# A change to a kernel

A Trainium2 kernel in raw Bass. Each change is traced through the code before it is run; then its result is given, and at the end why.

## The inputs

From the reference program:

~~~python
kernel_name = 'mk_conv_preact_d2_conv_nchw256_75f7cd'
~~~

The reference program's inputs, by name, type and shape:

~~~text
x: float32 [4, 256, 64, 64]
L0_conv_Wq: float32 [32, 256]
L0_conv_bq: float32 [32]
L0_conv_Wk: float32 [32, 256]
L0_conv_bk: float32 [32]
L0_conv_Wv: float32 [256, 256]
L0_conv_bv: float32 [256]
L0_conv_gamma: float32 [1]
L1_conv_w1: float32 [32, 256]
L1_conv_b1: float32 [32]
L1_conv_g1: float32 [32]
L1_conv_be1: float32 [32]
L1_conv_m1: float32 [32]
L1_conv_v1: float32 [32]
L1_conv_w2: float32 [256, 528]
L1_conv_b2: float32 [256]
L1_conv_g2: float32 [256]
L1_conv_be2: float32 [256]
L1_conv_m2: float32 [256]
L1_conv_v2: float32 [256]
~~~

## The kernel

This version passes the check below. Parts that the changes do not touch are left out, as marked.

~~~python
from contextlib import ExitStack
import concourse.bass as bass
from concourse import mybir
B, C, HW = 4, 256, 4096
CK = C // 8
MID = 32
PAIRS = MID * (MID + 1) // 2
P = 128
CH = 512
NCH = HW // CH
NT = HW // P
QT = CH // P
H2 = C // P
GROUP = 8
REM = PAIRS - 4 * P
W2C = 4 * P + 96
GN_EPS = 1e-5
BN_EPS = 1e-5
GN_MAX = 182.0
TINY = 1e-30
F16_TOP = 2.0 ** 15
QK_TOP = 2.0 ** 14
M_ROWS = (2.0 ** 14, 2.0 ** 3)
LO = 2.0 ** 11
EXP_SHIFT = 8.0
SLOTS = 4
LEAD = 5
V_BQ, V_BK, V_BV, V_GAMMA, V_B1, V_G1, V_BE1, V_M1, V_V1 = 0, 1, 2, 4, 5, 6, 7, 8, 9
V_B2, V_G2, V_BE2, V_M2, V_V2, V_FROW, V_N = 10, 12, 14, 16, 18, 20, 21
def build(nc, x, wq, wk, wv, w1, w2, vec, ident, gmean, sel, out):
    f32, f16 = mybir.dt.float32, mybir.dt.float16
    ACT = mybir.ActivationFunctionType
    ALU = mybir.AluOpType
    AX = mybir.AxisListType.X
    ds = bass.ds
    ctx = ExitStack()
    with ctx:
        def sb(name, shape, dt):
            return ctx.enter_context(nc.sbuf_tensor(name, shape, dt))
        def sem(name):
            return ctx.enter_context(nc.semaphore(name))
        xa = sb("xa", [P, H2, HW], f32)
        xs = sb("xs", [P, H2, HW], f32)
        xh = sb("xh", [P, H2, HW], f16)
        xl = sb("xl", [P, H2, HW], f16)
        fst = sb("fst", [P, HW], f16)
        gst = sb("gst", [P, HW], f16)
        xn = sb("xn", [P, 2, H2, CH], f32)
        hth = sb("hth", [P, NT, C + 1], f16)
        htl = sb("htl", [P, NT, C], f16)
# ... lines 51 to 67 left out
        gve = [sb(f"gve{i}", [P, H2], f32) for i in range(2)]
        rstd = [sb(f"rstd{i}", [P, H2], f32) for i in range(2)]
        nbias = [sb(f"nbias{i}", [P, H2], f32) for i in range(2)]
        ht32 = htl[:].rearrange("p t c -> p (t c)").bitcast(f32)
        ht16 = htl[:].rearrange("p t c -> p (t c)")
# ... lines 73 to 98 left out
        exps = sb("exps", [P, 4], f32)
        carrier = sb("carrier", [P, 1], f32)
        spare = sb("spare", [P, 16], f32)
        bq = sb("bq", [96, 1], f32)
# ... lines 103 to 105 left out
        gbv = sb("gbv", [P, H2], f32)
        s1a = sb("s1a", [P, 1], f32)
        t1a = sb("t1a", [P, 1], f32)
        sc2 = sb("sc2", [P, H2], f32)
        t2 = sb("t2", [P, H2], f32)
        acc = [ctx.enter_context(nc.psum_tensor(f"acc{i}", [P, CH], f32)) for i in range(QT)]
        sps = [ctx.enter_context(nc.psum_tensor(f"sps{i}", [P, CH], f32)) for i in range(2)]
        tps = [ctx.enter_context(nc.psum_tensor(f"tps{i}", [P, CH], f32)) for i in range(2)]
# ... lines 114 to 117 left out
        set_dve = sem("set_dve")
        set_pool = sem("set_pool")
        set_pe = sem("set_pe")
        set_act = sem("set_act")
# ... lines 122 to 125 left out
        gn_pow = sem("gn_pow")
        gn_ok = sem("gn_ok")
        xh_ok = sem("xh_ok")
        xn_act, xn_dve = sem("xn_act"), sem("xn_dve")
        xl_ok = sem("xl_ok")
        f_mm, g_mm, h_mm = sem("f_mm"), sem("g_mm"), sem("h_mm")
        f_hi, g_hi, h_hi = sem("f_hi"), sem("g_hi"), sem("h_hi")
# ... lines 133 to 158 left out
            def __init__(self, eng, s, base=0):
                self.eng, self.s, self.base, self.n = eng, s, base, 0
            def __call__(self, ins):
                ins.then_inc(self.s, 1)
                self.n += 1
                self.eng.wait_ge(self.s, self.base + self.n)
        AHEAD = 3
        LAST_PIECES = [(t, NCH - 1) for t in range(QT)] + [(QT, NCH - 2), (QT, NCH - 1)]
        FIRST_LAST = (NCH - 1) * LEAD - 1
        NORM_AT = NCH - 4
        SPLITS = NT - QT + 1
        NLOADS = 9
        GN_STEPS = 6
        M_STEPS = 4
        xv = x.rearrange("b (h p) n -> b p h n", p=P)
        ov = out.rearrange("b (h p) n -> b p h n", p=P)
        R_BANK = [acc[1], acc[2], acc[3], tps[0], tps[1]]
        Y_BANK = acc[0]
        Z_BANK = sps
        (K_NQ, K_NK, K_PR, K_SUM, K_C2, K_A, K_BB, K_T, K_RS1, K_INV1, K_T1, K_YB, K_A2, K_AA, K_IA) = range(15)
        K_RV, K_RW, K_INV2, K_MX, K_U, K_W = 16, 18, 20, 22, 24, 26
        mark = {}
        def h_bank(c, k):
            return acc[2 * (c % 2) + k]
        @block.sync
        def _(sp):
# ... lines 185 to 187 left out
            for c in range(NCH):
                sp.dma_start(xa[:, :, c * CH:(c + 1) * CH], xv[0, :, :, c * CH:(c + 1) * CH]).then_inc(x_in[c], 16)
            def store(b, c):
                sp.wait_ge(res_ok, b * NCH + c + 1)
                sp.dma_start(ov[ds(b, 1), :, :, c * CH:(c + 1) * CH].rearrange("a p h n -> (a p) h n"),
                             og[:, c % 2]).then_inc(og_free[c % 2], 16)
            with sp.Fori(0, B - 1) as b:
                for c in range(NCH):
                    sp.wait_ge(x1_ok, 2 * (b * NCH + c + 1))
                    sp.dma_start(xa[:, :, c * CH:(c + 1) * CH],
                                 xv[ds(b + 1, 1), :, :, c * CH:(c + 1) * CH].rearrange("a p h n -> (a p) h n")
                                 ).then_inc(x_next, 16)
# ... lines 200 to 208 left out
        def _(dve):
            V = nc.vector
            s = Steps(dve, set_dve)
            def col(k, n=1, p=P):
                return sc[0:p, k:k + n]
            def vc(k, n=1, p=P):
                return vs[0:p, k:k + n]
            carried = [0]
            def carry_wait():
                carried[0] = (carried[0] + 1) % 16
                V.memset(spare[:, carried[0]:carried[0] + 1], 0.0)
            counted = [0]
            def first_stats():
                c, h = divmod(counted[0], H2)
                counted[0] += 1
                if h == 0:
                    dve.wait_ge(x_in[c], 16)
                ins = V.bn_stats(bst[0][:, h, c], xa[:, h, c * CH:(c + 1) * CH])
                if counted[0] == H2 * NCH:
                    ins.then_inc(st_ok, 1)
            def s2(ins):
                ins.then_inc(set_dve, 1)
                s.n += 1
                if counted[0] < H2 * NCH:
                    first_stats()
                dve.wait_ge(set_dve, s.n)
            def magnitude(o, v, least, step=s):
                step(V.scalar_tensor_tensor(o, v, -1.0, v, ALU.mult, ALU.max))
                step(V.tensor_scalar(o, o, least, None, ALU.add))
            s(V.memset(gst[96:P, :], 0.0))
            mark["zeros"] = s.n
            dve.wait_ge(w_in, 16 * NLOADS)
            dve.wait_ge(set_pool, 1)
            s(V.tensor_scalar(col(K_W), vc(V_V1), BN_EPS, None, ALU.add))
            s(V.tensor_scalar(col(K_W + 1, 2), vc(V_V2, 2), BN_EPS, None, ALU.add))
            mark["variances"] = s.n
            s(V.tensor_copy(idh[:], idn[:]))
            s(V.tensor_reduce(col(K_NQ, 1, 96), wqn[:], AX, ALU.add, apply_absolute_value=True))
            s(V.tensor_reduce(col(K_NK, 1, 96), wkn[:], AX, ALU.add, apply_absolute_value=True))
            magnitude(col(K_U, 2, 96), vc(V_BQ, 2, 96), TINY)
            s(V.tensor_tensor(col(K_NQ, 2, 96), col(K_NQ, 2, 96), col(K_U, 2, 96), ALU.add))
            s(V.tensor_tensor(col(K_PR, 1, 96), col(K_NQ, 1, 96), col(K_NK, 1, 96), ALU.mult))
            mark["bounds"] = s.n
            dve.wait_ge(set_pe, 1)
            s(V.tensor_scalar(esc[:], tps[1][:, 0:1], GN_MAX ** 2 / QK_TOP ** 2, None, ALU.mult))
            s(V.reciprocal(col(K_C2), esc[:]))
            s(V.reciprocal(col(K_BB, 1, 96), col(K_NQ, 1, 96)))
            s(V.scalar_tensor_tensor(col(K_T, 1, 96), col(K_NK, 1, 96), col(K_C2, 1, 96), col(K_BB, 1, 96),
                                     ALU.mult, ALU.mult))
            mark["ratio"] = s.n
            dve.wait_ge(set_pool, 3)
            s(V.reciprocal(col(K_T, 1, 96), col(K_A, 1, 96)))
            s(V.tensor_tensor(col(K_BB, 1, 96), col(K_T, 1, 96), col(K_C2, 1, 96), ALU.mult))
            s(V.tensor_scalar(wqn[:], wqn[:], col(K_A, 1, 96), None, ALU.mult))
            s(V.tensor_scalar(wkn[:], wkn[:], col(K_BB, 1, 96), None, ALU.mult))
            s(V.tensor_tensor(bq[:], vc(V_BQ, 1, 96), col(K_A, 1, 96), ALU.mult))
            s(V.tensor_tensor(bk[:], vc(V_BK, 1, 96), col(K_BB, 1, 96), ALU.mult))
            def moments(n, layer):
                g = Steps(dve, gn_dve, n * GN_STEPS)
                dve.wait_ge(st_ok, n + 1)
                carry_wait()
                for h in range(H2):
                    last = V.bn_aggr(bag[layer][:, h], bst[layer][:, h].rearrange("p c k -> p (c k)"))
                g(last)
                g(V.tensor_tensor(gmq[layer][:], bag[layer][:, :, 0], bag[layer][:, :, 0], ALU.mult))
                g(V.tensor_copy(gin[layer][:, :, 0], bag[layer][:, :, 0]))
                V.tensor_tensor(gin[layer][:, :, 1], bag[layer][:, :, 1], gmq[layer][:], ALU.add).then_inc(gn_in, 1)
            s(V.tensor_reduce(col(K_RV, 2), wvn, AX, ALU.add, apply_absolute_value=True))
            s(V.tensor_scalar(col(K_RV, 2), col(K_RV, 2), TINY, GN_MAX / F16_TOP, ALU.add, ALU.mult))
            s(V.reciprocal(col(K_RW, 2), col(K_RV, 2)))
            for h in range(H2):
                s(V.tensor_scalar(wvn[:, h], wvn[:, h], col(K_RW + h), None, ALU.mult))
            s(V.tensor_scalar(vout[:], col(K_RV, 2), vc(V_GAMMA), None, ALU.mult))
            s(V.tensor_scalar(gbv[:], vc(V_BV, 2), vc(V_GAMMA), None, ALU.mult))
            s(V.tensor_scalar(mw[:, 4], mw[:, 0], 0.0, col(K_C2), ALU.mult, ALU.add))
            s(V.tensor_scalar(mw[:, 4], mw[:, 4], EXP_SHIFT, None, ALU.mult))
            mark["scaled_qkv"] = s.n
            s2(V.tensor_reduce(col(K_MX, 2), w2n, AX, ALU.max, apply_absolute_value=True))
            s2(V.tensor_scalar(col(K_MX, 2), col(K_MX, 2), TINY, 2.0 ** -14, ALU.add, ALU.mult))
            s2(V.reciprocal(col(K_U, 2), col(K_MX, 2)))
            for h in range(H2):
                s2(V.tensor_scalar(w2n[:, h], w2n[:, h], col(K_U + h), None, ALU.mult))
            s2(V.tensor_reduce(col(K_RS1), w1n[:], AX, ALU.add, apply_absolute_value=True))
            s2(V.tensor_tensor(col(K_INV1), vc(V_G1), col(K_W), ALU.mult))
            s2(V.tensor_tensor(col(K_YB), col(K_RS1), col(K_INV1), ALU.mult))
            s2(V.tensor_scalar(col(K_RS1), col(K_RS1), TINY, 2.0 ** -7, ALU.add, ALU.mult))
            s2(V.reciprocal(col(K_U), col(K_RS1)))
            s2(V.tensor_scalar(w1n[:], w1n[:], col(K_U), None, ALU.mult))
            mark["scaled"] = s.n
            s2(V.tensor_tensor(col(K_T1), vc(V_B1), vc(V_M1), ALU.subtract))
            s2(V.scalar_tensor_tensor(col(K_T1), col(K_T1), col(K_INV1), vc(V_BE1), ALU.mult, ALU.add))
            magnitude(col(K_T), col(K_YB), 0.0, s2)
            s2(V.tensor_scalar(col(K_YB), col(K_T), GN_MAX, None, ALU.mult))
            magnitude(col(K_U), col(K_T1), 1e-15, s2)
            s2(V.tensor_tensor(col(K_YB), col(K_YB), col(K_U), ALU.add))
            s2(V.tensor_tensor(col(K_YB), col(K_YB), col(K_YB), ALU.mult))
            mark["squares"] = s.n
            dve.wait_ge(set_act, 1)
            V.tensor_tensor(wqT[:, 1], acc[0][:, 0:192].rearrange("p (h c) -> p h c", h=2), wqT[:, 0], ALU.subtract)
            V.tensor_tensor(wkT[:, 1], acc[1][:, 0:192].rearrange("p (h c) -> p h c", h=2), wkT[:, 0], ALU.subtract)
            s2(V.tensor_tensor(wvT[:, 1], acc[2][:].rearrange("p (h c) -> p h c", h=2), wvT[:, 0], ALU.subtract))
            mark["weights_qkv"] = s.n
            dve.wait_ge(set_pe, 4)
            s2(V.tensor_scalar(col(K_T), tps[1][:, 8:9], 1.0 / F16_TOP, None, ALU.mult))
            s2(V.reciprocal(col(K_A2), col(K_T)))
            mark["square"] = s.n
            s2(V.tensor_tensor(col(K_INV2, 2), vc(V_G2, 2), col(K_W + 1, 2), ALU.mult))
            s2(V.tensor_tensor(t2[:], vc(V_B2, 2), vc(V_M2, 2), ALU.subtract))
            s2(V.tensor_tensor(t2[:], t2[:], col(K_INV2, 2), ALU.mult))
            s2(V.tensor_tensor(t2[:], t2[:], vc(V_BE2, 2), ALU.add))
            s2(V.tensor_tensor(col(K_INV2, 2), col(K_INV2, 2), col(K_MX, 2), ALU.mult))
            while counted[0] < H2 * NCH:
                first_stats()
            moments(0, 0)
            dve.wait_ge(set_pool, 4)
            s2(V.tensor_tensor(col(K_T), col(K_AA), col(K_AA), ALU.mult))
            s2(V.reciprocal(col(K_IA), col(K_T)))
            s2(V.tensor_scalar(sc2[:], col(K_INV2, 2), col(K_IA), None, ALU.mult))
            s2(V.tensor_scalar(col(K_AA), col(K_AA), LO, None, ALU.mult))
            s2(V.tensor_tensor(col(K_T), col(K_INV1), col(K_RS1), ALU.mult))
            s2(V.tensor_tensor(s1a[:], col(K_T), col(K_AA), ALU.mult))
            s2(V.tensor_tensor(t1a[:], col(K_T1), col(K_AA), ALU.mult))
            def variance(n, layer):
                g = Steps(dve, gn_dve, n * GN_STEPS + 3)
                gs, gq, gv = gsb[layer], gmq[layer], gve[layer]
                dve.wait_ge(gn_pe, n + 1)
                g(V.tensor_copy(gs[:].rearrange("p h k -> p (h k)"), Y_BANK[:, 0:4]))
                g(V.tensor_tensor(gq[:], gs[:, :, 0], gs[:, :, 0], ALU.mult))
                g(V.tensor_tensor(gv[:], gs[:, :, 1], gq[:], ALU.subtract))
                V.tensor_scalar(gv[:], gv[:], 0.0, GN_EPS, ALU.max, ALU.add).then_inc(gn_var, 1)
            def bias(n, layer):
                dve.wait_ge(gn_pow, n + 1)
                V.scalar_tensor_tensor(nbias[layer][:], gsb[layer][:, :, 0], -1.0, rstd[layer][:], ALU.mult,
                                       ALU.mult).then_inc(gn_ok, 1)
            def normed(b, c):
                at = slice(c * CH, (c + 1) * CH)
                dve.wait_ge(xl_ok, (b * 2 + 1) * NCH + c + 1)
                for h in range(H2 if c < AHEAD else 1):
                    last = V.tensor_scalar(xn[:, c % 2, h], xs[:, h, at], rstd[1][:, h:h + 1], nbias[1][:, h:h + 1],
                                           ALU.mult, ALU.add)
                last.then_inc(xn_dve, 1)
            def query_low(n, c):
                at = slice(c * CH, (c + 1) * CH)
                dve.wait_ge(f_hi, n + 1)
                V.scalar_tensor_tensor(fst[64:96, at], sps[0][64:96, :], bq[64:96], fst[64:96, at],
                                       ALU.add, ALU.subtract).then_inc(f_lo, 1)
            def key_low(n, c):
                at = slice(c * CH, (c + 1) * CH)
                dve.wait_ge(g_hi, n + 1)
                V.scalar_tensor_tensor(gst[32:64, at], sps[1][32:64, :], bk[32:64], gst[32:64, at],
                                       ALU.add, ALU.subtract).then_inc(g_lo, 1)
            def value_low(n, c, k):
                dve.wait_ge(h_hi, 2 * n + k + 1)
                t = c * QT + 2 * k
                V.tensor_tensor(htl[:, t:t + 2], h_bank(c, k)[:].rearrange("p (t c) -> p t c", t=2),
                                hth[:, t:t + 2, 0:C], ALU.subtract).then_inc(h_lo, 1)
            def piece_max(n, tile, c, par):
                dve.wait_ge(t_mm, n + 1)
                V.reduce_max(mx[:, ds(tile, 1), c], tps[par][:], AX).then_inc(t_free, 1)
            def tile_max(n, tile, k):
                dve.wait_ge(t_free, n + 2)
                carry_wait()
                V.tensor_reduce(nm[:, k:k + 1], mx[:, ds(tile, 1)], AX, ALU.max, negate=True).then_inc(nm_ok, 1)
            def finish_block(n, J, half_):
                dve.wait_ge(o_mm, 2 * n + half_ + 1)
                at = ds(J * CH, CH)
                V.scalar_tensor_tensor(xs[:, half_, at], tps[1 - half_][:], vout[:, half_:half_ + 1],
                                       xa[:, half_, at], ALU.mult, ALU.add).then_inc(x1_ok, 1)
            def stats(n, J, half_):
                dve.wait_ge(x1_ok, 2 * n + half_ + 1)
                return V.bn_stats(bst[1][:, half_, ds(J, 1)].rearrange("p a k -> p (a k)"), xs[:, half_, ds(J * CH, CH)])
            def next_stats(b, c, h):
                dve.wait_ge(x_next, 16 * (b * NCH + c + 1))
                return V.bn_stats(bst[0][:, h, ds(c, 1)].rearrange("p a k -> p (a k)"), xa[:, h, ds(c * CH, CH)])
            def divide(b, J):
                n = b * NCH + J
                for j in range(QT):
                    if j + 1 < QT:
                        dve.wait_ge(acc_mm, n * (QT - 1) + j + 1)
                    else:
                        dve.wait_ge(p_free, SLOTS + (n + 1) * NT)
                    V.reciprocal(rinv[:, j:j + 1], acc[j][:, C:C + 1]).then_inc(rinv_ok, 1)
                for j in (2, 3):
                    dve.wait_ge(rinv_ok, n * QT + j + 1)
                    V.tensor_scalar(ot[:, j], acc[j][:, 0:C], rinv[:, j:j + 1], None, ALU.mult).then_inc(ot_dve, 1)
            def group(b, J, q, maxima=True, pending=True, finish=False, closing=False):
                k = J * QT + q
                T = b * (NT * NCH) + J * NT + q * 8
                N = b * (NT * NCH) + (k + LEAD) * 8
                for u in range(8):
                    dve.wait_ge(p32_ok, T + u + 1)
                    V.tensor_tensor(pl[:, u % SLOTS], p32[:, u % SLOTS], ph[:, u % SLOTS],
                                    ALU.subtract).then_inc(pl_ok, 1)
                    if closing and u == 7:
                        divide(b, J)
                    if u == 0 and pending:
                        piece_max(N - 1, k + LEAD - 1, 7, 1)
                        tile_max(N, k + LEAD - 1, (q + LEAD - 1) % QT)
                    if finish and u in (1, 2):
                        if u == 1:
                            dve.wait_ge(bv_ok, b + 1)
                        finish_block(b * NCH + J - 1, J - 1, u - 1)
                    if finish and u in (2, 3):
                        stats(b * NCH + J - 1, J - 1, u - 2)
                    if finish and u in (6, 7):
                        next_stats(b, J - 1, u - 6)
                    if maxima and u:
                        piece_max(N + u - 1, k + LEAD, u - 1, (u - 1) % 2)
            def products(n, g, par):
                rows = P if g < 4 else 96
                dve.wait_ge(sel_mm, 5 * n + g + 1)
                dve.wait_ge(y_ok, n + 1)
                V.tensor_tensor(pb[0:rows, g], ybig[0:rows, par], R_BANK[g][0:rows, :],
                                ALU.mult).then_inc(pb_ok, 1)
            def product_low(n, g):
                dve.wait_ge(qh_ok, 5 * n + g + 1)
                if g < 4:
                    V.scalar_tensor_tensor(ql[g], qh[g], -LO, pb[:, g], ALU.mult,
                                           ALU.add).then_inc(ql_ok, 1)
                else:
                    V.scalar_tensor_tensor(qh[g][64:96, :], qh[g][64:96, :], -LO, pb[64:96, g], ALU.mult,
                                           ALU.add).then_inc(ql_ok, 1)
            def y_low(n, par):
                dve.wait_ge(yh_ok, n + 1)
                V.scalar_tensor_tensor(yst[32:64, par], yst[32:64, par], -LO, ybig[32:64, par], ALU.mult,
                                       ALU.add).then_inc(yl_ok, 1)
            variance(0, 0)
            dve.wait_ge(set_act, 2)
            V.tensor_tensor(w1T[:, 1], acc[3][:, 0:256].rearrange("p (h c) -> p h c", h=2), w1T[:, 0], ALU.subtract)
            V.tensor_tensor(w2T[:, 1, 0:2], sps[0][:].rearrange("p (g c) -> p g c", g=2), w2T[:, 0, 0:2], ALU.subtract)
            V.tensor_tensor(w2T[:, 1, 2:4], sps[1][:].rearrange("p (g c) -> p g c", g=2), w2T[:, 0, 2:4], ALU.subtract)
            s(V.tensor_tensor(w2r[32:64, :], tps[0][32:64, 0:C], w2r[32:64, :], ALU.subtract))
            mark["weights"] = s.n
            bias(0, 0)
            with dve.Fori(0, B) as b:
                for c in range(NCH):
                    n = b * NCH + c
                    def early(t, c=c):
                        if c and t < LEAD:
                            i = (c - 1) * LEAD + t
                            piece_max(b * (NT * NCH) + i, t, c - 1, i % 2)
                    early(0)
                    query_low(n, c)
                    early(1)
                    key_low(n, c)
                    if c < NCH - 1:
                        value_low(n, c, 0)
                    early(2)
                    if c < NCH - 1:
                        value_low(n, c, 1)
                    early(3)
                    if c < NCH - 1:
                        early(4)
                for i, (t, c) in enumerate(LAST_PIECES):
                    i += FIRST_LAST
                    piece_max(b * (NT * NCH) + i, t, c, i % 2)
                    if (t, c) == (QT - 1, NCH - 1):
                        dve.wait_ge(t_free, b * (NT * NCH) + i + 1 + 2)
# ... lines 467 to 471 left out
                    dve.wait_ge(m_rows, b * NT + t - QT + 1)
                    tile_max(b * (NT * NCH) + NCH * LEAD, t, t % QT)
                group(b, 0, 0, pending=False)
                with dve.Fori(0, NCH - 2) as J:
                    for q in (1, 2, 3):
                        group(b, J, q, closing=(q == 3))
                    group(b, J + 1, 0, finish=True)
                for q in (1, 2, 3):
                    group(b, NCH - 2, q, maxima=(q < 3), closing=(q == 3))
                group(b, NCH - 1, 0, maxima=False, pending=False, finish=True)
                for q in (1, 2, 3):
                    group(b, NCH - 1, q, maxima=False, pending=False, closing=(q == 3))
                for h in range(H2):
                    finish_block(b * NCH + NCH - 1, NCH - 1, h)
                for h in range(H2):
                    last = stats(b * NCH + NCH - 1, NCH - 1, h)
                last.then_inc(st_ok, 1)
                moments(b * 2 + 1, 1)
                variance(b * 2 + 1, 1)
                bias(b * 2 + 1, 1)
                dve.wait_ge(gn_ok, b * 2 + 2)
                normed(b, 0)
                dve.wait_ge(xn_dve, b * NCH + 1)
                dve.wait_ge(xh_ok, b * (2 * NCH) + NCH + 1)
                for h in range(H2):
                    last = V.tensor_tensor(xl[:, h, 0:CH], xn[:, 0, h], xh[:, h, 0:CH], ALU.subtract)
                last.then_inc(xl_ok, 1)
                for c in range(1, AHEAD):
                    normed(b, c)
                y_low(b * NCH, 0)
                products(b * NCH, 0, 0)
                products(b * NCH, 1, 0)
                for c in range(NCH):
                    n = b * NCH + c
                    more = c + 1 < NCH
                    product_low(n, 0)
                    products(n, 2, c % 2)
                    product_low(n, 1)
                    products(n, 3, c % 2)
                    if more:
                        y_low(n + 1, (c + 1) % 2)
                    product_low(n, 2)
                    products(n, 4, c % 2)
                    if c == NORM_AT + 1:
                        bias(b * 2 + 2, 0)
                    product_low(n, 3)
                    if more:
                        products(n + 1, 0, (c + 1) % 2)
                    product_low(n, 4)
                    if more:
                        products(n + 1, 1, (c + 1) % 2)
                    if c + AHEAD < NCH:
                        normed(b, c + AHEAD)
                    if c == 0:
                        for h in range(H2):
                            last = next_stats(b, NCH - 1, h)
                        last.then_inc(st_ok, 1)
                    if c == 1:
                        moments(b * 2 + 2, 0)
                    if c == NORM_AT:
                        variance(b * 2 + 2, 0)
        @block.gpsimd
        def _(pool):
            nc.gpsimd.memset(exps[:, 0:3], -0.5).then_inc(xl_ok, 2)
            nc.gpsimd.memset(exps[:, 3:4], 0.5).then_inc(t_free, 2)
            nc.gpsimd.memset(mrow[:, 0:1], 0.0).then_inc(p_free, SLOTS)
            nc.gpsimd.memset(mrow[:, 1:2], 0.0).then_inc(ot_act, 2)
            nc.gpsimd.memset(ones[:, 0:P // 4], 1.0).then_inc(ot_dve, 2)
            nc.gpsimd.memset(mrow[:, 2:QT], 0.0).then_inc(m_ok, QT)
            nc.gpsimd.memset(hth[:, :, C:C + 1], 1.0).then_inc(og_free[0], 16)
            nc.gpsimd.memset(ones[:, P // 4:P // 2], 1.0).then_inc(og_free[1], 16)
            for i in range(2):
                nc.gpsimd.memset(mw[:, i], M_ROWS[i])
                nc.gpsimd.memset(mw[:, 2 + i], 1 / M_ROWS[i])
            nc.gpsimd.memset(ones[:, P // 2:], 1.0).then_inc(set_pool, 1)
            pool.wait_ge(set_pool, 1)
            pool.wait_ge(set_dve, mark["variances"])
            nc.gpsimd.tensor_tensor(sc[:, K_W:K_W + 3], sc[:, K_W:K_W + 3], exps[:, 0:3],
                                    ALU.pow).then_inc(set_pool, 1)
            pool.wait_ge(set_dve, mark["ratio"])
            nc.gpsimd.tensor_tensor(sc[0:96, K_A:K_A + 1], sc[0:96, K_T:K_T + 1], exps[0:96, 3:4],
                                    ALU.pow).then_inc(set_pool, 1)
            pool.wait_ge(set_dve, mark["square"])
            nc.gpsimd.tensor_tensor(sc[:, K_AA:K_AA + 1], sc[:, K_A2:K_A2 + 1], exps[:, 3:4],
                                    ALU.pow).then_inc(set_pool, 1)
            def power(n, layer):
                pool.wait_ge(gn_var, n)
                nc.gpsimd.tensor_tensor(rstd[layer][:], gve[layer][:], exps[:, 0:2], ALU.pow).then_inc(gn_pow, 1)
            def low(b, layer, c):
                at = slice(c * CH, (c + 1) * CH)
                pool.wait_ge(xh_ok, (b * 2 + layer) * NCH + c + 1)
                pool.wait_ge(xn_dve if layer else xn_act, b * NCH + c + 1)
                for h in range(H2):
                    last = nc.gpsimd.tensor_tensor(xl[:, h, at], xn[:, c % 2, h], xh[:, h, at], ALU.subtract)
                last.then_inc(xl_ok, 1)
            def split_max(n, k, splits):
                pool.wait_ge(nm_ok, n + 1)
                pool.wait_ge(m_ok, n + 1)
                wide = k.stop - k.start
                step = Steps(pool, m_pool, splits * M_STEPS)
                tt = nc.gpsimd.tensor_tensor
                def wt(i):
                    return mw[:, i, 0:wide]
                step(tt(r3[:, k], nm[:, k], wt(4), ALU.add))
                step(tt(mrow[:, k, 96], r3[:, k], wt(2), ALU.mult))
                step(tt(r2[:, k], mrow[:, k, 96], wt(0), ALU.mult))
                step(tt(r1[:, k], r3[:, k], r2[:, k], ALU.subtract))
                tt(mrow[:, k, 97], r1[:, k], wt(3), ALU.mult).then_inc(m_rows, wide)
            def residual(b, c):
                pool.wait_ge(z_ok, 2 * (b * NCH + c + 1))
                pool.wait_ge(og_free[c % 2], 16 * (b * (NCH // 2) + c // 2 + 1))
                for h in range(H2):
                    last = nc.gpsimd.tensor_tensor(og[:, c % 2, h], xs[:, h, c * CH:(c + 1) * CH],
                                                   zt[:, c % 2, h], ALU.add)
                last.then_inc(res_ok, 1)
            power(1, 0)
            for c in range(AHEAD):
                low(0, 0, c)
            with pool.Fori(0, B) as b:
                for c in range(AHEAD, NCH):
                    low(b, 0, c)
                pool.wait_ge(xh_ok, b * (2 * NCH) + NCH)
                pool.wait_ge(xn_act, b * NCH + NCH)
                nc.gpsimd.tensor_tensor(carrier[:], exps[:, 0:1], exps[:, 0:1], ALU.mult)
                for h in range(H2):
                    last = nc.gpsimd.tensor_scalar(xa[:, h], xa[:, h], 1.0, gbv[:, h:h + 1], ALU.mult, ALU.add)
                last.then_inc(bv_ok, 1)
                split_max(b * NT + QT - 1, slice(0, QT), b * SPLITS)
                with pool.Fori(1, NT // QT) as jj:
                    for u in range(QT):
                        split_max(b * NT + jj * QT + u, slice(u, u + 1), b * SPLITS + 1 - QT + jj * QT + u)
                power(b * 2 + 2, 1)
                pool.wait_ge(xl_ok, b * (2 * NCH) + NCH + 3)
                for c in range(1, AHEAD):
                    low(b, 1, c)
                for c in range(NCH):
                    if c + AHEAD < NCH:
                        low(b, 1, c + AHEAD)
                    if c == NORM_AT:
                        power(b * 2 + 3, 0)
# ... lines 612 to 618 left out
        def _(act):
            A = nc.scalar.activation
            act.wait_ge(set_pool, 1)
            act.wait_ge(set_dve, mark["zeros"])
            act.wait_ge(w_in, 16 * NLOADS)
# ... lines 624 to 633 left out
            act.wait_ge(set_act, 2)
            A(w2T[:, 2], w2T[:, 0], ACT.Copy, scale=1.0 / LO)
            A(w2r[64:96, :], w2r[64:96, :], ACT.Copy, scale=1.0 / LO).then_inc(set_act, 1)
            def high(b, layer, c, h):
                last = A(xh[:, h, c * CH:(c + 1) * CH], (xs if layer else xa)[:, h, c * CH:(c + 1) * CH],
                         ACT.Identity, bias=nbias[layer][:, h:h + 1], scale=rstd[layer][:, h:h + 1])
                if h == H2 - 1:
                    last.then_inc(xh_ok, 1)
            def normed(b, c, h):
                if h == 0:
                    act.wait_ge(xl_ok, b * (2 * NCH) + c + 1)
                last = A(xn[:, c % 2, h], xa[:, h, c * CH:(c + 1) * CH], ACT.Identity,
                         bias=nbias[0][:, h:h + 1], scale=rstd[0][:, h:h + 1])
                if h == H2 - 1:
                    last.then_inc(xn_act, 1)
            def norm(b, c):
                for h in range(H2):
                    high(b, 0, c, h)
                for h in range(H2):
                    normed(b, c, h)
            def project_high(n, c):
                at = slice(c * CH, (c + 1) * CH)
                act.wait_ge(f_mm, n + 1)
                A(fst[0:96, at], sps[0][0:96, :], ACT.Identity, bias=bq[:]).then_inc(f_hi, 1)
                act.wait_ge(g_mm, n + 1)
                A(gst[0:96, at], sps[1][0:96, :], ACT.Identity, bias=bk[:]).then_inc(g_hi, 1)
                for k in range(2):
                    act.wait_ge(h_mm, 2 * n + k + 1)
                    t = c * QT + 2 * k
                    A(hth[:, t:t + 2, 0:C], h_bank(c, k)[:].rearrange("p (t c) -> p t c", t=2),
                      ACT.Copy).then_inc(h_hi, 1)
            def divide(b, J):
                for j in (0, 1):
                    act.wait_ge(rinv_ok, (b * NCH + J) * QT + j + 1)
                    A(ot[:, j], acc[j][:, 0:C], ACT.Copy, scale=rinv[:, j:j + 1]).then_inc(ot_act, 1)
            def group(b, J, q, rows=True, finish=False):
                k = J * QT + q
                T = b * (NT * NCH) + J * NT + q * 8
                for u in range(8):
                    act.wait_ge(s_mm, T + u + 1)
                    act.wait_ge(p_free, T + u + 1)
                    A(ph[:, u % SLOTS], sps[u % 2][:], ACT.Exp, scale=esc[:]).then_inc(ph_ok, 1)
                    A(p32[:, u % SLOTS], sps[u % 2][:], ACT.Exp, scale=esc[:]).then_inc(p32_ok, 1)
                    if finish and u == 1:
                        divide(b, J - 1)
                    if rows and u == 4:
                        act.wait_ge(m_mm, b * NT + k + LEAD)
                        A(gst[96:98, ds((k + LEAD - 1) * P, P)], tps[0][96:98, 0:P], ACT.Copy).then_inc(m_ok, 1)
            def y_out(n, par):
                act.wait_ge(y_mm, n + 1)
                A(ybig[:, par], Y_BANK[:], ACT.Relu, bias=t1a[:], scale=s1a[:]).then_inc(y_ok, 1)
            def y_high(n, par):
                act.wait_ge(y_ok, n + 1)
                A(yst[:, par], ybig[0:64, par], ACT.Copy, scale=1.0 / LO).then_inc(yh_ok, 1)
            def z_out(n, c):
                for h in range(H2):
                    act.wait_ge(z_mm, 2 * n + h + 1)
                    if c >= 2:
                        act.wait_ge(res_ok, n - 1)
                    A(zt[:, c % 2, h], Z_BANK[h][:], ACT.Relu, bias=t2[:, h:h + 1],
                      scale=sc2[:, h:h + 1]).then_inc(z_ok, 1)
            def product_high(n, g):
                rows = P if g < 4 else 96
                act.wait_ge(pb_ok, 5 * n + g + 1)
                A(qh[g][0:rows, :], pb[0:rows, g], ACT.Copy, scale=1.0 / LO).then_inc(qh_ok, 1)
            act.wait_ge(gn_ok, 1)
            for c in range(AHEAD):
                norm(0, c)
            with act.Fori(0, B) as b:
                for c in range(NCH):
                    if c + AHEAD < NCH:
                        norm(b, c + AHEAD)
                    project_high(b * NCH + c, c)
                act.wait_ge(m_mm, b * NT + QT)
                A(gst[96:98, 0:CH], tps[0][96:98, :], ACT.Copy).then_inc(m_ok, QT)
                group(b, 0, 0)
                with act.Fori(0, NCH - 2) as J:
                    for q in (1, 2, 3):
                        group(b, J, q)
                    group(b, J + 1, 0, finish=True)
                for q in (1, 2, 3):
                    group(b, NCH - 2, q)
                group(b, NCH - 1, 0, rows=False, finish=True)
                for q in (1, 2, 3):
                    group(b, NCH - 1, q, rows=False)
                divide(b, NCH - 1)
                act.wait_ge(gn_ok, 2 * b + 2)
                for c in range(AHEAD - 1):
                    for h in range(H2):
                        high(b, 1, c, h)
                y_out(b * NCH, 0)
                y_high(b * NCH, 0)
                for h in range(H2):
                    high(b, 1, AHEAD - 1, h)
                product_high(b * NCH, 0)
                for c in range(NCH):
# ... lines 730 to 738 left out
                    product_high(n, 2)
                    if c + AHEAD < NCH:
                        act.wait_ge(xl_ok, (b * 2 + 1) * NCH + c + AHEAD + 1)
                        A(xn[:, (c + AHEAD) % 2, 1], xs[:, 1, (c + AHEAD) * CH:(c + AHEAD + 1) * CH], ACT.Identity,
                          bias=nbias[1][:, 1:2], scale=rstd[1][:, 1:2])
                        high(b, 1, c + AHEAD, 0)
                    if c == NORM_AT + 1:
                        act.wait_ge(gn_ok, 2 * b + 3)
                        high(b + 1, 0, 0, 0)
                        high(b + 1, 0, 0, 1)
                    if c == NORM_AT + 2:
                        high(b + 1, 0, 1, 0)
                        high(b + 1, 0, 1, 1)
                    product_high(n, 3)
                    if c + AHEAD < NCH:
                        high(b, 1, c + AHEAD, 1)
                    if c in (NORM_AT + 1, NORM_AT + 2):
                        normed(b + 1, c - NORM_AT - 1, 0)
                        normed(b + 1, c - NORM_AT - 1, 1)
                    product_high(n, 4)
                    if more:
                        product_high(n + 1, 0)
                z_out(b * NCH + NCH - 1, NCH - 1)
                norm(b + 1, 2)
        @block.tensor
        def _(pe):
            mm = nc.tensor.matmul
            pe.wait_ge(w_in, 16 * NLOADS)
            pe.wait_ge(set_pool, 1)
            pe.wait_ge(set_dve, mark["bounds"])
            mm(tps[1][:, 0:1], ones[0:CK, :], sc[0:CK, K_PR:K_PR + 1], start=True, stop=True).then_inc(set_pe, 1)
# ... lines 770 to 790 left out
            def three(out, wT, at, cols):
                for i in range(H2):
                    for w, v in ((0, xh), (0, xl), (1, xh)):
                        last = mm(out, wT[:, w, i, cols], v[:, i, at], start=(i == 0 and w == 0 and v is xh),
                                  stop=(i == H2 - 1 and w == 1))
                return last
            def moments(n, layer):
                pe.wait_ge(gn_in, n + 1)
                mm(Y_BANK[:, 0:4], gm[:], gin[layer][:].rearrange("p h k -> p (h k)"), start=True,
                   stop=True).then_inc(gn_pe, 1)
            def queries(b, c):
                n = b * NCH + c
                pe.wait_ge(xl_ok, b * (2 * NCH) + c + 3)
                if c:
                    pe.wait_ge(f_lo, n)
                three(sps[0][0:96, :], wqT, slice(c * CH, (c + 1) * CH), slice(0, 96)).then_inc(f_mm, 1)
            def keys(b, c):
                n = b * NCH + c
                if c:
                    pe.wait_ge(g_lo, n)
                three(sps[1][0:96, :], wkT, slice(c * CH, (c + 1) * CH), slice(0, 96)).then_inc(g_mm, 1)
            def values(b, c, k):
                n = b * NCH + c
                if c >= 2:
                    pe.wait_ge(h_lo, 2 * (n - 2) + k + 1)
                for e in range(2):
                    t = (c * QT + 2 * k + e) * P
                    for i in range(H2):
                        for w, v in ((0, xh), (1, xh), (0, xl)):
                            last = mm(h_bank(c, k)[:, e * C:(e + 1) * C], v[:, i, t:t + P], wvT[:, w, i],
                                      start=(i == 0 and w == 0 and v is xh), stop=(i == H2 - 1 and v is xl))
                last.then_inc(h_mm, 1)
            def piece(n, tile, c, par):
                pe.wait_ge(t_free, n + 1)
                mm(tps[par][:], gst[0:96, ds(tile * P, P)], fst[0:96, c * CH:(c + 1) * CH], start=True,
                   stop=True).then_inc(t_mm, 1)
            def scores(T, tile, J, par, first=False):
                if not first:
                    pe.wait_ge(p32_ok, T - 1)
                mm(sps[par][:], fst[:, tile * P:(tile + 1) * P], gst[:, ds(J * CH, CH)], start=True,
                   stop=True).then_inc(s_mm, 1)
            def transposed(n, h):
                pe.wait_ge(ot_act, 2 * (n + 2))
                pe.wait_ge(ot_dve, 2 * (n + 2))
                for j in range(QT):
                    last = tr(tps[1 - h][:, j * P:(j + 1) * P], ot[:, j, h * P:(h + 1) * P], idn[:])
                last.then_inc(o_mm, 1)
            def group(b, J, q, maxima=True, rows=True, finish=False, end=False):
                k = J * QT + q
                T = b * (NT * NCH) + J * NT + q * 8
                N = b * (NT * NCH) + (k + LEAD) * 8
                for u in range(8):
                    t = q * 8 + u
                    if t + 2 < NT:
                        scores(T + u + 2, t + 2, J, u % 2)
                    elif not end:
                        if t + 2 == NT:
                            pe.wait_ge(m_ok, b * NT + (J + 2) * QT + QT)
                        scores(T + u + 2, t + 2 - NT, J + 1, u % 2)
                    if rows and u == 4:
                        tile = k + LEAD - 1
                        if maxima:
                            pe.wait_ge(t_free, N + u + 1)
                        pe.wait_ge(m_rows, b * NT + tile + 1)
                        mm(tps[0][:, 0:P], mrow[:, (q + LEAD - 1) % QT], idh[:], start=True,
                           stop=True).then_inc(m_mm, 1)
                    if finish and u in (1, 2):
                        n = b * NCH + J - 1
                        if maxima:
                            pe.wait_ge(t_free, N + u + 1)
                        transposed(n, u - 1)
                    slot = u % SLOTS
                    pe.wait_ge(ph_ok, T + u + 1)
                    for j in range(QT):
                        if t == 0:
                            pe.wait_ge(ot_act if j < 2 else ot_dve, (b * NCH + J) * 2 + j % 2 + 1)
                        w = ph[:, slot, j * P:(j + 1) * P]
                        mm(acc[j][:, 0:C + 1], w, hth[:, t], start=(t == 0), stop=False)
                        mm(acc[j][:, 0:C], w, htl[:, t], start=False, stop=False)
                    if rows and u == 4:
                        pe.wait_ge(m_ok, b * NT + tile + 1 + QT)
                    if finish and u in (1, 2):
                        pe.wait_ge(x1_ok, 2 * n + u)
                    if maxima:
                        piece(N + u, k + LEAD, u, u % 2)
                    pe.wait_ge(pl_ok, T + u + 1)
                    for j in range(QT):
                        last = mm(acc[j][:, 0:C + 1], pl[:, slot, j * P:(j + 1) * P], hth[:, t], start=False,
                                  stop=(t == NT - 1))
                        if t == NT - 1 and j + 1 < QT:
                            last.then_inc(acc_mm, 1)
                    last.then_inc(p_free, 1)
            def project_y(b, c):
                n = b * NCH + c
                pe.wait_ge(xl_ok, b * (2 * NCH) + NCH + c + 3)
                pe.wait_ge(y_ok, n)
                three(Y_BANK[:], w1T, slice(c * CH, (c + 1) * CH), slice(0, P)).then_inc(y_mm, 1)
            def project_first_y(b):
                pe.wait_ge(xh_ok, b * (2 * NCH) + NCH + 1)
                for i in range(H2):
                    for w in range(2):
                        mm(Y_BANK[:], w1T[:, w, i], xh[:, i, 0:CH], start=(i == 0 and w == 0), stop=False)
                pe.wait_ge(xl_ok, b * (2 * NCH) + NCH + 3)
                mm(Y_BANK[:], w1T[:, 0, 0], xl[:, 0, 0:CH], start=False, stop=False)
                mm(Y_BANK[:], w1T[:, 0, 1], xl[:, 1, 0:CH], start=False, stop=True).then_inc(y_mm, 1)
            def select(par, g):
                cols = slice(g * P, min((g + 1) * P, W2C))
                rows = P if g < 4 else 96
                mm(R_BANK[g][0:rows, :], selh[:, cols], yst[:, par], start=True, stop=True).then_inc(sel_mm, 1)
# ... lines 900 to 904 left out
                    def early(t, c=c):
                        if c and t < LEAD:
                            if t == 0:
                                pe.wait_ge(f_lo, b * NCH + c)
                                pe.wait_ge(g_lo, b * NCH + c)
                            if t == QT and c == 1:
                                pe.wait_ge(g_lo, b * NCH + 2)
                            i = (c - 1) * LEAD + t
                            piece(b * (NT * NCH) + i, t, c - 1, i % 2)
# ... lines 914 to 1001 left out
def kernel(x, L0_conv_Wq, L0_conv_bq, L0_conv_Wk, L0_conv_bk, L0_conv_Wv, L0_conv_bv, L0_conv_gamma,
# ... lines 1003 to 1009 left out
    def column(i, c):
        lo, hi = sorted((c, (c + i) % MID))
        return base[hi - lo] + lo
# ... lines 1013 to 1017 left out
    for i in range(MID // 2):
        for c in range(MID):
            sel[(c + i) % MID, i * MID + c] = 1
            sel[MID + (c + i) % MID, i * MID + c] = 1 / LO
    for r in range(3):
        at = 4 * P + r * 32
        w2p[:, at:at + REM] = np.asarray(L1_conv_w2)[:, rest]
        for c in range(REM):
            sel[(c + MID // 2) % MID, at + c] = 1
            sel[MID + (c + MID // 2) % MID, at + c] = 1 / LO
    vec = np.zeros((P, V_N), f)
    for k, v in ((V_BQ, L0_conv_bq), (V_BK, L0_conv_bk)):
        vec[:96, k] = np.tile(np.asarray(v), 3)
    vec[:, V_GAMMA] = np.asarray(L0_conv_gamma)[0]
    for k, v in ((V_B1, L1_conv_b1), (V_G1, L1_conv_g1), (V_BE1, L1_conv_be1), (V_M1, L1_conv_m1),
                 (V_V1, L1_conv_v1)):
        vec[:, k] = np.tile(np.asarray(v), 4)
# ... lines 1035 to 1038 left out
    arrays = {
        "x": np.ascontiguousarray(np.asarray(x).reshape(B, C, HW)),
        "wq": np.tile(np.asarray(L0_conv_Wq), (3, 1)),
        "wk": np.tile(np.asarray(L0_conv_Wk), (3, 1)),
        "wv": np.ascontiguousarray(np.asarray(L0_conv_Wv).reshape(H2, P, C).transpose(1, 0, 2)),
        "w1": np.tile(np.asarray(L1_conv_w1), (4, 1)),
# ... lines 1045 to 1051 left out
    args = [nc.dram_tensor(k, a.shape, mybir.dt.from_np(a.dtype), kind="ExternalInput").ap()
            for k, a in arrays.items()]
    args.append(nc.dram_tensor("out", (B, C, HW), mybir.dt.float32, kind="ExternalOutput").ap())
# ... lines 1055 to 1058 left out
~~~

## The check

Each version is built for the chip and then run in the instruction-level simulator with its race detector on. The run must end, and the outputs must be finite and agree with the reference within bounds. A version can fail by a data race, a semaphore race, a deadlock, NaN or inf, wrong values, a read of memory that it has not written, or a refusal by the build. The simulator fills memory that was never written with NaN and refuses most reads of bytes that still belong to an earlier tile.

## Change 1, to the kernel above

~~~diff
--- before.py
+++ after.py
@@ -320,14 +320,6 @@
             while counted[0] < H2 * NCH:
                 first_stats()
             moments(0, 0)
-            dve.wait_ge(set_pool, 4)
-            s2(V.tensor_tensor(col(K_T), col(K_AA), col(K_AA), ALU.mult))
-            s2(V.reciprocal(col(K_IA), col(K_T)))
-            s2(V.tensor_scalar(sc2[:], col(K_INV2, 2), col(K_IA), None, ALU.mult))
-            s2(V.tensor_scalar(col(K_AA), col(K_AA), LO, None, ALU.mult))
-            s2(V.tensor_tensor(col(K_T), col(K_INV1), col(K_RS1), ALU.mult))
-            s2(V.tensor_tensor(s1a[:], col(K_T), col(K_AA), ALU.mult))
-            s2(V.tensor_tensor(t1a[:], col(K_T1), col(K_AA), ALU.mult))
             def variance(n, layer):
                 g = Steps(dve, gn_dve, n * GN_STEPS + 3)
                 gs, gq, gv = gsb[layer], gmq[layer], gve[layer]
@@ -347,6 +339,11 @@
                     last = V.tensor_scalar(xn[:, c % 2, h], xs[:, h, at], rstd[1][:, h:h + 1], nbias[1][:, h:h + 1],
                                            ALU.mult, ALU.add)
                 last.then_inc(xn_dve, 1)
+            def first_low(b, layer):
+                dve.wait_ge(xh_ok, b * (2 * NCH) + layer * NCH + 1)
+                for h in range(H2):
+                    last = V.tensor_tensor(xl[:, h, 0:CH], xn[:, 0, h], xh[:, h, 0:CH], ALU.subtract)
+                last.then_inc(xl_ok, 1)
             def query_low(n, c):
                 at = slice(c * CH, (c + 1) * CH)
                 dve.wait_ge(f_hi, n + 1)
@@ -440,6 +437,20 @@
             s(V.tensor_tensor(w2r[32:64, :], tps[0][32:64, 0:C], w2r[32:64, :], ALU.subtract))
             mark["weights"] = s.n
             bias(0, 0)
+            dve.wait_ge(gn_ok, 1)
+            for h in range(H2):
+                last = V.tensor_scalar(xn[:, 0, h], xa[:, h, 0:CH], rstd[0][:, h:h + 1], nbias[0][:, h:h + 1],
+                                       ALU.mult, ALU.add)
+            s(last)
+            first_low(0, 0)
+            dve.wait_ge(set_pool, 4)
+            s(V.tensor_tensor(col(K_T), col(K_AA), col(K_AA), ALU.mult))
+            s(V.reciprocal(col(K_IA), col(K_T)))
+            s(V.tensor_scalar(sc2[:], col(K_INV2, 2), col(K_IA), None, ALU.mult))
+            s(V.tensor_scalar(col(K_AA), col(K_AA), LO, None, ALU.mult))
+            s(V.tensor_tensor(col(K_T), col(K_INV1), col(K_RS1), ALU.mult))
+            s(V.tensor_tensor(s1a[:], col(K_T), col(K_AA), ALU.mult))
+            s(V.tensor_tensor(t1a[:], col(K_T1), col(K_AA), ALU.mult))
             with dve.Fori(0, B) as b:
                 for c in range(NCH):
                     n = b * NCH + c
@@ -492,10 +503,7 @@
                 dve.wait_ge(gn_ok, b * 2 + 2)
                 normed(b, 0)
                 dve.wait_ge(xn_dve, b * NCH + 1)
-                dve.wait_ge(xh_ok, b * (2 * NCH) + NCH + 1)
-                for h in range(H2):
-                    last = V.tensor_tensor(xl[:, h, 0:CH], xn[:, 0, h], xh[:, h, 0:CH], ALU.subtract)
-                last.then_inc(xl_ok, 1)
+                first_low(b, 1)
                 for c in range(1, AHEAD):
                     normed(b, c)
                 y_low(b * NCH, 0)
@@ -540,6 +548,7 @@
             nc.gpsimd.memset(mrow[:, 2:QT], 0.0).then_inc(m_ok, QT)
             nc.gpsimd.memset(hth[:, :, C:C + 1], 1.0).then_inc(og_free[0], 16)
             nc.gpsimd.memset(ones[:, P // 4:P // 2], 1.0).then_inc(og_free[1], 16)
+            nc.gpsimd.memset(carrier[:], 0.0).then_inc(xn_act, 1)
             for i in range(2):
                 nc.gpsimd.memset(mw[:, i], M_ROWS[i])
                 nc.gpsimd.memset(mw[:, 2 + i], 1 / M_ROWS[i])
@@ -585,7 +594,8 @@
                                                    zt[:, c % 2, h], ALU.add)
                 last.then_inc(res_ok, 1)
             power(1, 0)
-            for c in range(AHEAD):
+            pool.wait_ge(xl_ok, 3)
+            for c in range(1, AHEAD):
                 low(0, 0, c)
             with pool.Fori(0, B) as b:
                 for c in range(AHEAD, NCH):
@@ -657,6 +667,7 @@
                 A(fst[0:96, at], sps[0][0:96, :], ACT.Identity, bias=bq[:]).then_inc(f_hi, 1)
                 act.wait_ge(g_mm, n + 1)
                 A(gst[0:96, at], sps[1][0:96, :], ACT.Identity, bias=bk[:]).then_inc(g_hi, 1)
+            def value_high(n, c):
                 for k in range(2):
                     act.wait_ge(h_mm, 2 * n + k + 1)
                     t = c * QT + 2 * k
@@ -697,13 +708,20 @@
                 act.wait_ge(pb_ok, 5 * n + g + 1)
                 A(qh[g][0:rows, :], pb[0:rows, g], ACT.Copy, scale=1.0 / LO).then_inc(qh_ok, 1)
             act.wait_ge(gn_ok, 1)
-            for c in range(AHEAD):
+            for h in range(H2):
+                high(0, 0, 0, h)
+            for c in range(1, AHEAD):
                 norm(0, c)
             with act.Fori(0, B) as b:
                 for c in range(NCH):
+                    project_high(b * NCH + c, c)
                     if c + AHEAD < NCH:
-                        norm(b, c + AHEAD)
-                    project_high(b * NCH + c, c)
+                        for h in range(H2):
+                            high(b, 0, c + AHEAD, h)
+                    value_high(b * NCH + c, c)
+                    if c + AHEAD < NCH:
+                        for h in range(H2):
+                            normed(b, c + AHEAD, h)
                 act.wait_ge(m_mm, b * NT + QT)
                 A(gst[96:98, 0:CH], tps[0][96:98, :], ACT.Copy).then_inc(m_ok, QT)
                 group(b, 0, 0)
~~~

### Trace

1. The diff in order.
 - DVE setup: the block from `dve.wait_ge(set_pool, 4)` to `t1a` leaves its place before `variance`. It writes `sc` columns K_T, K_AA and K_IA, plus `sc2`, `s1a` and `t1a`, and increments semaphore `set_dve`.
 - DVE: new helper `first_low(b, layer)`, touching `xl[:, h, 0:CH]`, `xn[:, 0]`, `xh`, `xh_ok`, `xl_ok`.
 - DVE after `bias(0, 0)`: a wait on `gn_ok`, two `tensor_scalar` into `xn[:, 0, h]`, `first_low(0, 0)`, then the moved block with `s` for `s2`.
 - DVE loop: the inline layer 1 subtraction becomes `first_low(b, 1)`.
 - Pool: a memset of `carrier` adds 1 to `xn_act`; the prologue waits `xl_ok >= 3` and runs `low` for c = 1, 2 only.
 - ACT: `value_high` is split from `project_high`; the prologue does only `high` for piece 0; the loop becomes project, high, value, normed.

2. Moved block, its producers. K_AA comes from Pool's third `pow`, the fourth `set_pool` increment, which waits only for `mark["square"]`. That mark is set before both the old and new places. Pool runs this `pow` before `power(1, 0)`, so `set_pool >= 4` does not depend on anything DVE does later. K_INV1, K_RS1, K_T1 and K_INV2 were each written by an `s2` step, which waits. Does anything rewrite them between the old and new places? `variance` writes `gsb`, `gmq`, `gve`; `bias` writes `nbias`; the weight subtractions write `w1T`, `w2T`, `w2r`. None touches `sc`.

3. Moved block, its readers. `s1a` and `t1a` are read by `y_out`, `sc2` by `z_out`. They now come after `mark["weights"]`, so a wait on that mark no longer covers them. The first such ACT read follows `act.wait_ge(gn_ok, 2 * b + 2)`, for b = 0 the value 2. The second `gn_ok` increment is DVE's `bias(1, 1)`, long after the seven `s` steps have each waited for their own completion. Ordered.

4. Numbering of `set_dve`. `s2` increments the same `s.n`, and by then `counted` has reached 16, so `s` and `s2` are equivalent. Seven steps move behind `mark["weights"]`, which drops by seven along with the count actually reached there. Earlier marks do not move. Some users of marks are in lines 770 to 790 and 900 to 904, which are left out; the names and the work in front of each printed mark, apart from the moved block, are the same.

5. New DVE writes of `xn[:, 0, h]`. Inputs: `xa` piece 0 (its `x_in[0]` was awaited in `first_stats`), `rstd[0]` (Pool; `bias` waited `gn_pow >= 1`), `nbias[0]` (DVE). The Trainium skill's VectorE page warns that a statistic used as the next op's pointer scalar is read stale without a semaphore. `dve.wait_ge(gn_ok, 1)` is that wait, and `bias(0, 0)` is the first incrementer. Both pointer scalars are fp32 [P, 1], as is the tensor, so the operands are legal. `s(last)` waits before the subtraction reads `xn`. Only h = 1 carries the increment; the DVE queue is in order, and the h = 0 write is far ahead of its read, with the whole h = 1 instruction and a wait between.

6. Can `first_low(0, 0)` hang? It waits `xh_ok >= 0*16 + 0 + 1 = 1`. ACT now does `high(0, 0, 0, 0)` and `(…, 1)` right after `gn_ok >= 1`; the second increments `xh_ok`. `gn_ok` is already at 1 when DVE arrives. ACT reached that point after `set_act` work, which DVE also awaited with `set_act >= 2`; the third step there is ACT's own. Closed. In layer 1 the argument is b*16 + 8 + 1, the same number as the removed line.

7. `xl_ok` with two incrementers. Memset gives 2, DVE gives 3. Pool waits for 3 before `low(0, 0, 1)` (4) and `low(0, 0, 2)` (5). In the loop c = 3..7 gives 6..10, and layer 1's first piece 11. PE `queries(0, 0)` waits 3, which only DVE's increment can supply, since Pool's next one is held behind it. The memset increment precedes DVE's, since DVE waited on `set_pool`. No wait can be met by the wrong increment.

8. `xn_act`. Memset gives 1 in place of piece 0. ACT `norm(0, 1)` gives 2, `norm(0, 2)` 3, the loop up to 8. Pool's `low(0, 0, 1)` waits 2, c = 2 waits 3, c = 7 waits 8. Batch 1, c = 0 gives 9, which matches b*8 + 1. The ACT increments follow `gn_ok`, hence Pool's `power`, hence the memset. `carrier` is next written inside the loop by Pool itself, behind `pool.wait_ge(set_pool, 1)`, which a later Pool memset raises, and no printed line reads it.

9. `xn` slot reuse. `normed(0, 1)` waits `xl_ok >= 2` and writes slot 1, never used before. `normed(0, 2)` rewrites slot 0 and waits for 3, thus for DVE's last read in `first_low`. `normed(0, 3)` rewrites slot 1 at 4, that is after Pool's `low(0, 0, 1)`. The last, c = 7, waits 8, which is piece 5 done. Correct.

10. Does `xa` get overwritten under DVE's new read? Pool's in-place `gbv` add in the loop comes after Pool has seen `xl_ok >= 3`, which DVE raised after its read of `xa`. The next load into `xa` waits on `x1_ok`, later still.

11. ACT reordering, possible cycle. First trip: `project_high(0)` needs `f_mm`, `g_mm` 1, for which PE needs `xl_ok` 3. Then `high(3)`; `value_high(0)` needs `h_mm` 1 and 2; the printed `values` waits nothing for c < 2. Then `normed(3)` needs `xl_ok` 4, from prologue work. Middle trip, c = 3: `project_high(3)` needs queries with `xl_ok` 6, thus `low(3)`, thus `high(3)` and `normed(3)` of trip 0. Trip 4 issues piece 7, needed at trip 7. PE's loop order is partly left out (lines 900 to 904 and 914 on). Even a PE one piece ahead asks trip 0 only for `xl_ok` 4, which comes from the prologue.

12. DVE against the ACT split. `query_low` and `key_low` wait `f_hi`, `g_hi`; `value_low` waits `h_hi`. ACT still emits them in that order. Between them stands `high`, which waits for nothing, and after them `normed`, which waits only on Pool. Pool's `low` in that loop waits only on ACT. No cycle.

13. Is there an early overwrite of `xh`? In batch b >= 1, `high(b, 0, 3)` now comes after `project_high(b*8)`, later than before, and after `z_out` of the last piece of the previous batch, whose `z_mm` follows PE's use of `xh` in that batch. For PE reading piece 0 in batch 0, `xl_ok` 3 now carries ACT's `xh` through DVE's `xh_ok` wait, as Pool's wait did before.

14. Values. `xn` from DVE is `xa*rstd + nbias` in fp32; ACT's fused form may differ by a rounding. `xl = xn - xh` still restores the normalised value far below the fp16 step.

15. Weighing. Every count agrees and every moved read has a later wait in front of it. The riskiest new access is ACT's `normed(0, 2)` writing the `xn` slot that DVE filled and read; `act.wait_ge(xl_ok, b * (2 * NCH) + c + 1)` with the value 3 closes it. The remaining doubt is the unseen PE loop order. The forecast is a pass.

Verdict before the run: it passes the check (chance of passing: 90 in 100).

### Result

The version passed the check.

## Why change 1 passed

A near version failed with a semaphore race:

~~~text
SemaphoreRace: DVE (I-429) waits for semaphore $122 xn_act >= 1, which can be met by DVE (I-427) (incremented it to 1) and also by Activation (I-2614) (incremented it to 2): on hardware the wait may pass after either.
~~~

From that version to this one:

~~~diff
--- before.py
+++ after.py
@@ -442,6 +442,5 @@
                 last = V.tensor_scalar(xn[:, 0, h], xa[:, h, 0:CH], rstd[0][:, h:h + 1], nbias[0][:, h:h + 1],
                                        ALU.mult, ALU.add)
-            last.then_inc(xn_act, 1)
-            dve.wait_ge(xn_act, 1)
+            s(last)
             first_low(0, 0)
             dve.wait_ge(set_pool, 4)
@@ -550,4 +549,5 @@
             nc.gpsimd.memset(hth[:, :, C:C + 1], 1.0).then_inc(og_free[0], 16)
             nc.gpsimd.memset(ones[:, P // 4:P // 2], 1.0).then_inc(og_free[1], 16)
+            nc.gpsimd.memset(carrier[:], 0.0).then_inc(xn_act, 1)
             for i in range(2):
                 nc.gpsimd.memset(mw[:, i], M_ROWS[i])
~~~

The easiest place to break is the new DVE write of `xn[:, 0, h]`, which `first_low(0, 0)` reads on the same engine. The VectorE skill page says that the engine's drain does not make such a read safe, so the code puts a wait between them. The semaphore chosen decides the case.

The near version used `last.then_inc(xn_act, 1)` and `dve.wait_ge(xn_act, 1)`. ACT also increments `xn_act`: `normed(0, 1)` waits only for `xl_ok >= 2`, already given by the Pool memset, after `gn_ok >= 1`. Nothing orders that increment behind DVE's. The message says so: the wait for 1 can be met by DVE (I-427) or Activation (I-2614), the latter likely `normed(0, 1)`. If ACT came first, DVE could read `xn` before its write landed (not run).

Here `s(last)` waits on `set_dve`, which in the printed code only DVE increments, each step waited for in turn. The count that `xn_act` still owes comes from `nc.gpsimd.memset(carrier[:], 0.0).then_inc(xn_act, 1)`. It precedes the Pool memset that raises `set_pool`, and `act.wait_ge(set_pool, 1)` holds ACT behind that. So 1 + 2 + 5 = 8 is the count that `low(0, 0, 7)` waits for, and each `xn_act` wait has one meaning. The rule comes from the message; the orders come from the code.

The trace in hindsight. The forecast was right. Step 5 decided it: `s(last)` waits before the subtraction reads `xn`. Step 8 supplied the other half, the `xn_act` counts 1, 2, 3 up to 8 and the memset ordered before ACT's increments; these recount correctly. Step 15 ranked another access, `normed(0, 2)`, as riskiest; its wait for 3 is sound, but the near version broke at the wait that step 5 covers.



Steps 4, 6, 11 and 13 rested partly on left-out lines: the users of the marks, ACT's setup, and PE's loop order. The result settles in the simulator that those lines cause no deadlock or race; it settles nothing about the chip.

To carry over. When a change lets a second engine supply one count of a semaphore, check whether the other incrementer can come first at each wait; an engine's wait for its own write is safe on a semaphore that it alone increments, each step waited for in turn.
